# A change to a kernel

A Trainium2 kernel in raw Bass. Each change is traced through the code before it is run; then its result is given, and at the end why.

## The inputs

From the reference program:

~~~python
kernel_name = 'mk_metaformer_d4_conv_nchw256_r4_2789e0'
~~~

The reference program's inputs, by name, type and shape:

~~~text
x: float32 [4, 64, 16, 16]
L0_conv_W: float32 [64, 64]
L0_conv_b: float32 [64]
L0_ffn_Wr: float32 [64, 8]
L0_ffn_br: float32 [8]
L0_ffn_W1: float32 [8, 64, 128]
L0_ffn_b1: float32 [8, 128]
L0_ffn_W2: float32 [8, 128, 64]
L0_ffn_b2: float32 [8, 64]
L0_ffn_gamma: float32 [64]
L0_ffn_beta: float32 [64]
L1_conv_w1: float32 [64, 64, 1, 1]
L1_conv_b1: float32 [64]
L1_conv_w3: float32 [64, 64, 3, 3]
L1_conv_b3: float32 [64]
L1_conv_w5: float32 [64, 64, 5, 5]
L1_conv_b5: float32 [64]
L1_conv_wq: float32 [32, 64, 1, 1]
L1_conv_bq: float32 [32]
L1_conv_wk: float32 [32, 64, 1, 1]
L1_conv_bk: float32 [32]
L1_conv_wv: float32 [64, 64, 1, 1]
L1_conv_bv: float32 [64]
L1_conv_sigma: float32 []
L1_conv_ca_w1: float32 [4, 64, 1, 1]
L1_conv_ca_w2: float32 [64, 4, 1, 1]
L1_conv_sa_w: float32 [1, 2, 7, 7]
L1_conv_tail_w: float32 [64, 128, 1, 1]
L1_conv_tail_b: float32 [64]
L1_ffn_Wg: float32 [64, 8]
L1_ffn_bg: float32 [8]
L1_ffn_W1: float32 [8, 64, 256]
L1_ffn_b1: float32 [8, 256]
L1_ffn_W2: float32 [8, 256, 64]
L1_ffn_b2: float32 [8, 64]
L2_conv_conv_w: float32 [64, 256]
L2_conv_gamma: float32 [64]
L2_conv_beta: float32 [64]
L2_ffn_gate_w: float32 [64, 8]
L2_ffn_gate_b: float32 [8]
L2_ffn_W1: float32 [8, 64, 128]
L2_ffn_b1: float32 [8, 128]
L2_ffn_W2: float32 [8, 128, 64]
L2_ffn_b2: float32 [8, 64]
L3_conv_Wk: float32 [64, 64]
L3_conv_bk: float32 [64]
L3_conv_Wq: float32 [64, 64]
L3_conv_bq: float32 [64]
L3_conv_Wv: float32 [64, 64]
L3_conv_bv: float32 [64]
L3_conv_Wr: float32 [64, 64]
L3_conv_br: float32 [64]
L3_conv_w_dw: float32 [64, 2]
L3_ffn_gate_w: float32 [64, 8]
L3_ffn_gate_b: float32 [8]
L3_ffn_W1: float32 [8, 64, 128]
L3_ffn_b1: float32 [8, 128]
L3_ffn_W2: float32 [8, 128, 64]
L3_ffn_b2: float32 [8, 64]
~~~

## The kernel

This version passes the check below. Parts that the changes do not touch are left out, as marked.

~~~python
import math
import numpy as np
import concourse.bass as bass
from concourse import mybir
from contextlib import ExitStack
BATCH, CH, SIDE = 4, 64, 16
PIX = SIDE * SIDE
HALVES, INNER = 2, BATCH // 2
PART = HALVES * CH
PART_SCALE = 1024.0
COLS = INNER * PIX
TILES = COLS // 128
EXPERTS, TOP_K = 8, 2
HIDDEN = [128, 256, 128, 128]
# ... lines 15 to 17 left out
LN_EPS = [1e-6, 1e-5, 1e-5, 1e-6, 1e-5, 1e-6, 1e-5, 1e-6, 1e-5]
# ... lines 19 to 34 left out
        at, spans[pack] = 0, {}
# ... lines 36 to 40 left out
def metaformer(nc, a):
    F32, F16, BF16 = mybir.dt.float32, mybir.dt.float16, mybir.dt.bfloat16
    ALU, ACT, AX = mybir.AluOpType, mybir.ActivationFunctionType, mybir.AxisListType.X
    mm, tr = nc.tensor.matmul, nc.tensor.transpose
    act = nc.scalar.activation
    V, G = nc.vector, nc.gpsimd
    SPANS, WIDTHS = pack_plan()
    with ExitStack() as ctx:
        def sb(name, shape, dt=F32):
            return ctx.enter_context(nc.sbuf_tensor(name, shape, dt))
# ... lines 51 to 53 left out
        bank = [both[i // 2][:, (i % 2) * 512:(i % 2 + 1) * 512] for i in range(4)]
# ... lines 55 to 60 left out
        w2 = [sb(f"w2_{l}", [128, EXPERTS * CH * HIDDEN[l] // 128]) for l in range(4)]
# ... lines 62 to 73 left out
        normed = 3 * [sb(f"normed{k}", [PART, COLS]) for k in range(3)]
        x = [x_in] + (3 * [sb(f"x{k}", [PART, COLS]) for k in range(3)])[:8]
        split_x = [sb(f"split_x{h}", [128, COLS], F16) for h in range(HALVES)]
        padded = [sb(f"padded{h}", [128, INNER * PAD_SIDE * PAD_SIDE], F16) for h in range(HALVES)]
        hidden = [sb(f"hidden{i}", [128, 2 * COLS]) for i in range(3)]
        idle_work = sb("idle_work", [128, 512], BF16)
        last_wide = sb("last_wide", [PART, COLS])
        rest = sb("rest", [PART, COLS])
        term = [sb(f"term{i}", [PART, COLS]) for i in range(3)]
        total = sb("total", [PART, COLS])
        def P(p, name):
            o, w = SPANS[p][name]
            return pack[p][:, o:o + w]
        def chunk(t, j):
            return t[:, j * PIX:(j + 1) * PIX]
        def tile(t, i):
            return t[:, i * 128:(i + 1) * 128]
# ... lines 91 to 98 stand in the diff
            q_max q_ps q_sb qc_ps qc_sb qk_done qk_lin qk_sb qk_sq route_exp route_logits route_logits0
            route_parts routed route_rows route_shift route_transposed sa_in sa_map sa_ps small_loaded
            split_act split_lo split_pool tail toeplitz_loaded tok_a tok_d tok_ps v3_ps v3_rows
            v_hi v_lo v_rows v_rows_ps vtok vtok_ps w1_loaded0 w1_loaded1 w1_loaded2 w1_loaded3
            w1_split0 w1_split1 w1_split2 w1_split3 w2_loaded0 w2_loaded1 w2_loaded2 w2_loaded3 x_loaded
            x_ready y_ps z_ps z_rows""".split()
        S = {n: sem(n) for n in names}
        block = ctx.enter_context(nc.Block())
        @block.sync
        def _(sp):
            sp.dma_start(x_in[:, :], a["x"]).then_inc(S["x_loaded"], 16)
            sp.dma_start(pack["l0"][:, :], a["pack_l0"]).then_inc(S["l0_loaded"], 16)
            sp.dma_start(stage[0][:, :], a["w1_0"]).then_inc(S["w1_loaded0"], 16)
            sp.dma_start(w2[0][:, :], a["w2_0"]).then_inc(S["w2_loaded0"], 16)
# ... lines 113 to 116 left out
            sp.dma_start(w2[1][:, :], a["w2_1"]).then_inc(S["w2_loaded1"], 16)
            sp.dma_start(toeplitz[:, :], a["toeplitz"]).then_inc(S["toeplitz_loaded"], 16)
            sp.dma_start(pack["l2"][:, :], a["pack_l2"]).then_inc(S["l2_loaded"], 16)
            sp.dma_start(gauss[:, :], a["gauss"]).then_inc(S["gauss_loaded"], 16)
            for l in (2, 3):
                sp.dma_start(stage[l][:, :], a[f"w1_{l}"]).then_inc(S[f"w1_loaded{l}"], 16)
                sp.dma_start(w2[l][:, :], a[f"w2_{l}"]).then_inc(S[f"w2_loaded{l}"], 16)
# ... lines 124 to 132 left out
        ekey, query, qtok = mixer[0], mixer[1], mixer[2:6]
        usum = sb("usum", [128, INNER])
        ones = sb("ones", [128, 128])
        routed = sb("routed", [128, INNER * 16])
        l0 = {n: sb(f"l0_{n}", [128, 32]) for n in "logit shifted prob scaled shifted2 prob2 shifted3 first second".split()}
# ... lines 138 to 143 stand in the diff
        rt = {n: sb(f"rt_{n}", [128, 64]) for n in "logit shifted exp eq r oh1 rest oh2 mask picked weight rem less inverse".split()}
        rs_ = {n: sb(f"rts_{n}", [128, 8]) for n in "peak at peak2 sum inv".split()}
        parts = sb("parts", [128, TILES * 128], F16)
        rows = sb("rows", [128, COLS], F16)
# ... lines 148 to 152 left out
        L = [sb(f"L{h}", [96, COLS]) for h in range(2)]
# ... lines 154 to 170 left out
        spare = [buf[:, i * COLS:(i + 1) * COLS] for buf in hidden for i in range(2)]
        elev, lap = spare[0:3], spare[3:5]
        spare = [buf[:, i * COLS:(i + 1) * COLS] for buf in (relu_sim, sq_sim) for i in range(4)]
        y_sb = spare
# ... lines 175 to 177 left out
        mix_bd = sb("mix_bd", [128, 256])
        att_exp = sb("att_exp", [128, 6 * 64])
        att_peak, att_bias, att_z, att_inv = (sb(f"att_{n}", [128, 6]) for n in "peak bias z inv".split())
        mix_sum = sb("mix_sum", [128, 128])
# ... lines 182 to 189 stand in the diff
            return ap.rearrange("p (y x) -> p y x", x=SIDE)
        pads = [padded[h][:, :].rearrange("p (b y x) -> p b y x", b=INNER, y=PAD_SIDE) for h in range(2)]
        def spread_to(ap, n):
            g = ap.shape[1]
            return ap.unsqueeze(2).broadcast_to([ap.shape[0], g, n])
        def repeat(ap, n):
            return ap.unsqueeze(1).broadcast_to([ap.shape[0], n, ap.shape[1]])
        def g8(ap):
            return ap.rearrange("p (g e) -> p g e", e=8)
        class Steps:
            def __init__(self, eng, name):
                self.eng, self.sem, self.n = eng, S[name], 0
            def mark(self, ins):
                ins.then_inc(self.sem, 1)
                self.n += 1
                return self.n
            def link(self, ins):
                self.mark(ins)
                self.eng.wait_ge(self.sem, self.n)
        def x_count(k, j):
            return 2 * (k - 1) + j + 1
        fc_of = [h // 128 for h in HIDDEN]
# ... lines 212 to 218 stand in the diff
        NORM_TAIL = [5, 2, 4, 4, 0, 4, 1, 4, 1]
# ... lines 220 to 225 stand in the diff
                cols = out.shape[-1]
                for _ in range(n):
                    mm(out, idle_work[:, 0:128], idle_work[:, 0:cols], start=True, stop=True)
            def center(k, j, src, ready):
                ready(j)
                mm(bank[4 + j][:, 0:PIX], P("first", "center"), chunk(src, j), start=True, stop=True)\
                    .then_inc(S["ln_centered"], 1)
            def average(k, j):
                pe.wait_ge(S["ln_squared"], 2 * k + j + 1)
                mm(bank[6 + j][:, 0:PIX], P("first", "average"), chunk(squares, j), start=True, stop=True)\
# ... lines 236 to 240 left out
            def norm(k, src, ready):
                for j in range(INNER):
                    center(k, j, src, ready)
                averages(k)
            def x_ready(k):
                return lambda j: pe.wait_ge(S["x_ready"], x_count(k, j))
            def experts(l, k):
                fc, base = fc_of[l], unit_base[l]
# ... lines 249 to 262 left out
                def up_straight(u, j):
                    e, f = divmod(u, fc)
                    at = e * HIDDEN[l] + f * 128
# ... lines 266 to 273 left out
                def up_split(u):
                    e, f = divmod(u, fc)
                    at = e * HIDDEN[l] + f * 128
                    pe.wait_ge(S["moe_gelu"], base + u - 1)
                    if u == STRAIGHT:
                        pe.wait_ge(S[f"w1_split{l}"], 2)
                        pe.wait_ge(S["split_lo"], 4 * l + 4)
                        pe.wait_ge(S["split_act"], l + 1)
                        pe.wait_ge(S["split_pool"], 3 * l + 3)
# ... lines 283 to 289 left out
                def spread(e):
                    at, r = e // 2 * 128, slice(64 * (e % 2), 64 * (e % 2) + 32)
                    mm(bank[6 + e % 2][:, :], select[r, at:at + 128], rows[r, :], start=True, stop=True)\
                        .then_inc(S["moe_wide"], 1)
                def wide_pair(p):
                    if p == 0:
                        pe.wait_ge(S["route_rows"], l)
                    else:
                        pe.wait_ge(S["moe_term"], (NE - 1) * (l - 1) + 2 * p)
                    spread(2 * p)
                    spread(2 * p + 1)
                def wide_late(e):
                    pe.wait_ge(S["moe_term"], (NE - 1) * (l - 1) + e - 1)
                    spread(e)
                def wides(u, after_down):
                    if l == 0:
                        return
                    for p in range(NE // 2 - 1):
                        if pair_at(p) == u and (fc > 1) == after_down:
                            wide_pair(p)
# ... lines 310 to 318 stand in the diff
                    for n, cut in enumerate((slice(0, PIX), slice(PIX, 2 * PIX)) if by_chunk else (slice(0, 512),)):
                        out = last_y[n] if by_chunk else bank[4 + e % 2]
                        for h in range(HALVES):
                            last = mm(out[64 * h:64 * h + 64, cut], w2[l][:, (f * NE + e) * CH:(f * NE + e + 1) * CH],
                                      hidden[v % 3][:, h * 512 + cut.start:h * 512 + cut.stop],
                                      start=f == 0, stop=f == fc - 1)
                        if by_chunk and n == 0 and f == fc - 1:
                            last.then_inc(S["moe_y_first"], 1)
                    last.then_inc(S["moe_y"], 1)
# ... lines 328 to 361 left out
            pe.wait_ge(S["idle_work_zero"], 1)
            busy(11, bank[0][:, :])
            pe.wait_ge(S["first_loaded"], 16)
            norm(0, x[0], lambda j: pe.wait_ge(S["x_loaded"], 16))
            for j in range(INNER):
                pe.wait_ge(S["l0_xn"], j + 1)
                for h in range(HALVES):
                    for m in range(2):
                        at = j * PIX + m * 128
                        last = mm(bank[2 * j + h][:, m * PIX:(m + 1) * PIX], unit[64 * h:64 * h + 64, at:at + 128],
                                  chunk(unit, j)[64 * h:64 * h + 64, :], start=True, stop=True)
                    last.then_inc(S["l0_sim"], 1)
                if j == 0:
                    pe.wait_ge(S["l0_loaded"], 16)
                pe.wait_ge(S["ln_out"], j + 1)
                for i in (2 * j, 2 * j + 1):
                    last = mm(tile(bank[(4, 7)[j]], i), tile(normed[0], i), P("l0", "W"), start=True, stop=True)
                last.then_inc(S["l0_t"], 1)
            busy(2, bank[5][:, :])
            for j in range(INNER):
                pe.wait_ge(S["l0_t_rows"], j + 1)
                pe.wait_ge(S["l0_simsq"], 2 * j + 2)
                for m in range(2):
                    for h in range(HALVES):
                        at = (2 * j + m) * 128 + 64 * h
                        last = mm(bank[5 + j][64 * h:64 * h + 64, 0:PIX], t_rows[:, at:at + 64],
                                  sq_sim[:, (2 * j + h) * 512 + m * PIX:(2 * j + h) * 512 + (m + 1) * PIX],
                                  start=m == 0, stop=m == 1)
                last.then_inc(S["l0_mixed"], 1)
                if j == 0:
# ... lines 392 to 398 stand in the diff
                average(3, j)
            busy(NORM_TAIL[3], bank[0][:, :])
            image = lambda ap: ap.rearrange("p (y x) -> p y x", x=SIDE)
            def queries_keys(j):
                pe.wait_ge(S["l1_loaded"], 16)
                pe.wait_ge(S["conv_out"], j + 1)
                for h in range(HALVES):
                    last = mm(qk_ps[j][64 * h:64 * h + 64, 0:PIX], P("l1", f"qk{h}"), chunk(O, j), start=True, stop=True)
                last.then_inc(S["qk_done"], 1)
            def channel_hidden(j):
                pe.wait_ge(S["ca_in"], j + 1)
                pe.wait_ge(S["ca_top"], j + 1)
                mm(gate_ps[j][0:8, 0:2], P("l1", "ca1"), stats[:, 2 * j:2 * j + 2], start=True, stop=True)\
                    .then_inc(S["ca_h"], 1)
            def channel_gates(j):
                pe.wait_ge(S["small_loaded"], 48)
                pe.wait_ge(S["ca_r"], j + 1)
                mm(gate_ps[j][:, 0:1], ca2[0:8, :], ca_in[:, j:j + 1], start=True, stop=True).then_inc(S["ca_s"], 1)
# ... lines 417 to 424 left out
            def distances(j):
# ... lines 426 to 428 left out
                for h in range(HALVES):
                    for m in range(2):
                        at = j * PIX + m * 128
# ... lines 432 to 434 left out
            def gated_tokens(j):
                pe.wait_ge(S["gated_c"], j + 1)
                for m in range(2):
                    last = tr(tile(gate_ps[j], m), tile(gated, 2 * j + m), P("l0", "identity"))
                last.then_inc(S["c_tok"], 1)
            def spatial_gates(j):
                pe.wait_ge(S["toeplitz_loaded"], 16)
                pe.wait_ge(S["sa_in"], 2 * j + 2)
                for c in range(2):
                    for n in range(2):
                        for h in range(HALVES):
                            at = 8 * j + 4 * c + 2 * n + h
# ... lines 447 to 450 left out
            def attend(j, rows_=range(4)):
                pe.wait_ge(S["v_rows"], j + 1)
                pe.wait_ge(S["attn"], 2 * j + 2)
                for r in rows_:
                    for m in range(2):
                        for h in range(HALVES):
                            i = 2 * j + h
                            at = i * 512 + m * PIX + r
# ... lines 459 to 552 left out
                last = tr(tile(bank[3], i), tile(U, i), P("l0", "identity"))
# ... lines 554 to 570 left out
                    last = tr(tile(bank[b], i), tile(src, i), P("l0", "identity"))
# ... lines 572 to 587 left out
            for j in range(INNER):
                for n in range(2):
                    for h in range(HALVES):
                        at = (2 * j + n) * 128 + 64 * h
# ... lines 592 to 596 left out
            for j in range(INNER):
                for v, (en, ln) in enumerate((("e0", "v"), ("e1", "l1"), ("e2", "l2"))):
                    for n in range(2):
                        for h in range(HALVES):
                            at = (2 * j + n) * 128 + 64 * h
# ... lines 602 to 612 left out
                last = tr(tile(bank[1], i), tile(qtok[3], i), P("l0", "identity"))
# ... lines 614 to 623 left out
        def _(sc):
            sc.dma_start(pack["first"][:, :], a["pack_first"]).then_inc(S["first_loaded"], 16)
            nc.scalar.preload_act_table_set(ROOTS)
            st = Steps(sc, "act_chain")
            def square(k, j):
                sc.wait_ge(S["ln_centered"], 2 * k + j + 1)
                act(chunk(squares, j), bank[4 + j][:, 0:PIX], ACT.Square).then_inc(S["ln_squared"], 1)
            def inverse_deviation(k, j):
                sc.wait_ge(S["ln_variance"], 2 * k + j + 1)
                act(chunk(rstd, j), bank[6 + j][:, 0:PIX], ACT.Abs_reciprocal_sqrt,
                    bias=P("first", "eps6" if LN_EPS[k] == 1e-6 else "eps5")).then_inc(S["ln_rstd"], 1)
            def norm(k):
                for j in range(INNER):
                    square(k, j)
                for j in range(INNER):
                    inverse_deviation(k, j)
            def split(k, l):
                sc.wait_ge(S["ln_out"], 2 * k + 1)
                act(chunk(split_x[0], 0)[0:64, :], chunk(normed[k], 0)[0:64, :], ACT.Copy).then_inc(S["split_act"], 1)
                nc.scalar.preload_act_table_set("gelu_and_others")
            def tanh_half(out, in_):
                return act(out, in_, ACT.Tanh, scale=0.5)
            def experts(l, between):
                fc, base = fc_of[l], unit_base[l]
                for u in range(NE * fc):
                    e, f = divmod(u, fc)
                    if u >= 3:
                        sc.wait_ge(S["moe_y"], base + u - 2)
# ... lines 652 to 665 stand in the diff
                    act(last_wide[:, :], bank[7][:, :], ACT.Copy).then_inc(S["last_wide"], 1)
                nc.scalar.preload_act_table_set(ROOTS)
            def route_exp(l):
                def step(u):
                    if u == 0:
                        sc.wait_ge(S["route_shift"], l)
                        tanh_half(rt["exp"][:, :], rt["shifted"][:, :]).then_inc(S["route_exp"], 1)
                return step
            sc.wait_ge(S["first_loaded"], 16)
            for j in range(INNER):
                square(0, j)
            for j in range(INNER):
                sc.wait_ge(S["l0_q"], j + 1)
                act(chunk(rnorm, j), chunk(qnorm, j), ACT.Abs_reciprocal_sqrt, scale=float(CH << 10))\
                    .then_inc(S["l0_rn"], 1)
            for j in range(INNER):
                inverse_deviation(0, j)
            for i in range(BATCH):
                sc.wait_ge(S["l0_sim"], i + 1)
                act(relu_sim[:, i * 512:(i + 1) * 512], bank[i][:, :], ACT.Relu).then_inc(S["l0_relu"], 1)
            sc.wait_ge(S["w1_loaded0"], 16)
            act(w1_hi[0][:, :], stage[0][:, :], ACT.Copy).then_inc(S["w1_split0"], 1)
            norm(1)
            split(1, 0)
            def image_routing(u):
                if u in (0, 2):
                    n = (0, 2).index(u)
# ... lines 693 to 701 stand in the diff
            inverse_deviation(3, 0)
            square(3, 1)
            for j in range(INNER):
                if j:
                    inverse_deviation(3, 1)
                sc.wait_ge(S["ln_out"], 2 * 3 + j + 1)
                for h in range(HALVES):
                    act(pads[h][64 * h:64 * h + 64, j, 2:2 + SIDE, 2:2 + SIDE],
                        grid(chunk(normed[3], j)[64 * h:64 * h + 64, :]), ACT.Copy).then_inc(S["v_hi"], 1)
            nc.scalar.preload_act_table_set(EXPS)
            sc.wait_ge(S["pool_setup"], SETUP)
            def similarities(j):
                sc.wait_ge(S["neg_scale"], 1)
                marks = []
                for i in (2 * j, 2 * j + 1):
                    sc.wait_ge(S["dist"], i + 1)
                    cut = slice(i * 512, (i + 1) * 512)
                    marks.append(st.mark(act(simil[:, cut], bank[4 + i][:, :], ACT.Exp, scale=neg_scale[:, 0:1])))
                for i in (2 * j, 2 * j + 1):
                    cut = slice(i * 512, (i + 1) * 512)
                    sc.wait_ge(st.sem, marks[i - 2 * j])
                    act(attn[:, cut], simil[:, cut], ACT.Exp, bias=P("first", "minus_one")).then_inc(S["attn"], 1)
            def gate_pixels(j):
                sc.wait_ge(S["sa_ps"], j + 1)
                tanh_half(chunk(sa, j), gate_ps[j][:, 0:PIX]).then_inc(S["sa_map"], 1)
            for j in range(INNER):
                sc.wait_ge(S["conv_done"], j + 1)
                act(chunk(O, j), conv_ps[j][:, 0:PIX], ACT.Identity, bias=conv_b[:, 0:1],
                    accum_out=stats[:, 2 * j:2 * j + 1]).then_inc(S["conv_out"], 1)
                sc.wait_ge(S["qk_done"], j + 1)
                act(chunk(QK, j), qk_ps[j][:, 0:PIX], ACT.Identity, bias=P("l1", "qk_b")).then_inc(S["qk_sb"], 1)
                sc.wait_ge(S["qk_sb"], j + 1)
                for h in range(HALVES):
# ... lines 735 to 738 left out
                    if h == 0:
                        sc.wait_ge(S["ca_s"], j + 1)
# ... lines 741 to 781 left out
            for j in range(INNER):
                sc.wait_ge(S["att_in"], j + 1)
                for v in range(3):
                    c = 3 * j + v
                    act(att_exp[:, c * 64:(c + 1) * 64], bank[6 + j][:, v * 64:(v + 1) * 64], ACT.Exp,
                        scale=iZ[:, 2 + c:3 + c], bias=att_bias[:, c:c + 1], accum_out=att_z[:, c:c + 1])\
# ... lines 788 to 795 left out
        def _(ve):
            st = Steps(ve, "dve_chain")
            TT, TS, STT = V.tensor_tensor, V.tensor_scalar, V.scalar_tensor_tensor
            def rmax(out, in_):
                return V.tensor_reduce(out, in_, AX, ALU.max)
            def rsum(out, in_):
                return V.tensor_reduce(out, in_, AX, ALU.add)
# ... lines 803 to 805 left out
            def norm(k):
                for j in range(INNER):
                    norm_chunk(k, j)
            def split_low(k, l, j):
                for h in ((0, 1), (1, 0))[j]:
                    if (j, h) == (0, 0):
                        ve.wait_ge(S["split_act"], l + 1)
                    else:
                        ve.wait_ge(S["split_pool"], 3 * l + 1 + (j and 2 - h))
                    here, other = slice(64 * h, 64 * h + 64), slice(64 - 64 * h, 128 - 64 * h)
                    TT(chunk(split_x[h], j)[other, :], chunk(normed[k], j)[here, :], chunk(split_x[h], j)[here, :],
                       ALU.subtract).then_inc(S["split_lo"], 1)
            def first_at_peak(below, n, rank, out):
                c = lambda name: rt[name][:, 0:n]
                s = lambda name: rs_[name][:, 0:n // 8]
                st.link(STT(c("r"), below, 0.0, rank[:, 0:n], ALU.is_equal, ALU.mult))
                st.link(rmax(s("at"), g8(c("r"))))
                st.link(TT(g8(out), g8(c("r")), spread_to(s("at"), 8), ALU.is_equal))
            def without_first(values, n):
                st.link(STT(rt["rest"][:, 0:n], rt["oh1"][:, 0:n], -3e38, values, ALU.mult, ALU.add))
                st.link(rmax(rs_["peak2"][:, 0:n // 8], g8(rt["rest"][:, 0:n])))
# ... lines 827 to 830 left out
            def route(k, l):
# ... lines 832 to 840 left out
                rank, oh1, oh2, rest = P("l0", "rank"), rt["oh1"][:, :], rt["oh2"][:, :], rt["rest"][:, :]
# ... lines 842 to 910 left out
            def weights_lo(l):
                ve.wait_ge(S[f"w1_split{l}"], 1)
                TT(w1_lo[l][:, :], stage[l][:, :], w1_hi[l][:, :], ALU.subtract).then_inc(S[f"w1_split{l}"], 1)
            for j in range(INNER):
                ve.wait_ge(S["ln_variance"], j + 1)
                TS(chunk(qnorm, j), bank[6 + j][:, 0:PIX], 1e-16 / CH * LN_EPS[0], None, ALU.max).then_inc(S["l0_q"], 1)
            for j in range(INNER):
                ve.wait_ge(S["l0_rn"], j + 1)
                STT(chunk(unit, j), bank[4 + j][:, 0:PIX], 32.0, chunk(rnorm, j), ALU.mult, ALU.mult)\
                    .then_inc(S["l0_xn"], 1)
            norm(0)
            def squared(i):
                ve.wait_ge(S["l0_relu"], i + 1)
                cut = slice(i * 512, (i + 1) * 512)
                TT(sq_sim[:, cut], bank[i][:, :], relu_sim[:, cut], ALU.mult).then_inc(S["l0_simsq"], 1)
            def rows_with_bias(j):
                ve.wait_ge(S["l0_t"], j + 1)
                by_group = lambda t: chunk(t, j).rearrange("p (g c) -> p g c", c=64)
                TT(by_group(t_rows), by_group(bank[(4, 7)[j]]), repeat(P("l0", "b_row"), 4), ALU.add).then_inc(S["l0_t_rows"], 1)
            ve.wait_ge(S["l0_loaded"], 16)
# ... lines 931 to 934 left out
            for j in range(INNER):
                ve.wait_ge(S["l0_mixed"], j + 1)
                TT(chunk(x[1], j), bank[5 + j][:, 0:PIX], chunk(x[0], j), ALU.add).then_inc(S["x_ready"], 1)
            weights_lo(0)
            for j in range(INNER):
                ve.wait_ge(S["ln_rstd"], 2 * 1 + j + 1)
                STT(chunk(normed[1], j), bank[4 + j][:, 0:PIX], 1.0, chunk(rstd, j), ALU.mult, ALU.mult,
                    accum_out=usum[:, j:j + 1]).then_inc(S["ln_out"], 1)
                ve.wait_ge(S["ln_out"], 2 * 1 + j + 1)
                TS(routed[:, j * 16:(j + 1) * 16], P("l0", "router"), usum[:, j:j + 1], None, ALU.mult)\
                    .then_inc(S["routed"], 1)
            split_low(1, 0, 0)
            ve.wait_ge(S["route_logits0"], 1)
            s4 = lambda name: l0_small[name][:, 0:4]
            c4 = lambda name: g8(l0[name][:, :])
# ... lines 950 to 980 stand in the diff
            st.link(TT(g8(rt["oh2"][:, 0:32]), g8(r4), spread_to(rs_["at"][:, 0:4], 8), ALU.is_equal))
            ve.wait_ge(S["l0_exp"], 3)
            st.link(TS(s4("half"), s4("tanh"), 0.5, None, ALU.mult))
# ... lines 984 to 1015 stand in the diff
            for j in range(INNER):
                norm_chunk(2, j)
                ve.wait_ge(S["ln_out"], 2 * 2 + j + 1)
                STT(chunk(x[2], j), chunk(normed[2], j), P("l0", "gamma"), chunk(x1_beta, j), ALU.mult, ALU.add)\
                    .then_inc(S["x_ready"], 1)
            ve.wait_ge(S["borders_zero"], 2)
            for j in range(INNER):
                norm_chunk(3, j)
                for h in range(HALVES):
                    ve.wait_ge(S["v_hi"], 2 * j + h + 1)
                    here, other = slice(64 * h, 64 * h + 64), slice(64 - 64 * h, 128 - 64 * h)
                    win = lambda rows_: pads[h][rows_, j, 2:2 + SIDE, 2:2 + SIDE]
                    TT(win(other), grid(chunk(normed[3], j)[here, :]), win(here), ALU.subtract).then_inc(S["v_lo"], 1)
            ve.wait_ge(S["l1_loaded"], 16)
            st.link(TS(neg_scale[:, :], P("l1", "sigma"), P("l1", "sigma"), -2.0, ALU.mult, ALU.mult))
            V.reciprocal(neg_scale[:, :], neg_scale[:, :]).then_inc(S["neg_scale"], 1)
            weights_hi(1)
            weights_lo(1)
            def gate_channels(j):
# ... lines 1035 to 1037 left out
                rmax(top, chunk(O, j)).then_inc(S["ca_top"], 1)
                TS(mean, mean, 1.0 / PIX, None, ALU.mult).then_inc(S["ca_in"], 1)
# ... lines 1040 to 1044 left out
                for h in range(HALVES):
                    V.tensor_copy(chunk(R[h], j)[0:32, :], chunk(QK, j)[64 * h:64 * h + 32, :]).then_inc(S["qk_lin"], 1)
# ... lines 1047 to 1050 left out
                TS(chunk(gated, j), chunk(O, j), gate, None, ALU.mult).then_inc(S["gated_c"], 1)
# ... lines 1052 to 1180 left out
            for j in range(INNER):
# ... lines 1182 to 1186 left out
                mine = mix_sum[:, j * 64:(j + 1) * 64]
# ... lines 1188 to 1203 left out
        def _(po):
# ... lines 1205 to 1219 left out
            po.wait_ge(S["l1_loaded"], 16)
            G.tensor_tensor(sig2[:, :], P("l1", "cb1"), P("l1", "cb3"), ALU.add).then_inc(S["pool_chain"], 1)
            po.wait_ge(S["pool_chain"], 1)
            setup.link(G.tensor_tensor(conv_b[:, :], sig2[:, :], P("l1", "cb5"), ALU.add))
            setup.link(G.tensor_scalar(P("l1", "tail0"), P("l1", "tail0"), 0.5, None, ALU.mult))
            po.wait_ge(S["conv_loaded"], 48)
# ... lines 1226 to 1230 left out
            po.wait_ge(S["pool_chain"], 4)
            G.tensor_tensor(taps[:, 2, 2, :], taps[:, 2, 2, :], conv1[:, :], ALU.add).then_inc(S["pool_chain"], 1)
            po.wait_ge(S["pool_chain"], 5)
            G.tensor_copy(conv_hi[:, :], conv5[:, :]).then_inc(S["conv_split"], 1)
# ... lines 1235 to 1237 left out
            def corner_parts():
                po.wait_ge(S["l2_loaded"], 16)
                G.tensor_tensor(part[0], w[0], w[1], ALU.add).then_inc(S["corner_w"], 1)
                G.tensor_tensor(part[1], w[0], w[1], ALU.subtract).then_inc(S["corner_w"], 1)
                G.tensor_tensor(part[2], w[1], w[0], ALU.subtract).then_inc(S["corner_w"], 1)
            def corners_01():
                po.wait_ge(S["corner_w"], 3)
                G.tensor_tensor(corner[0], part[0], w[2], ALU.add).then_inc(S["corner_w"], 1)
                G.tensor_tensor(corner[1], part[1], w[2], ALU.subtract).then_inc(S["corner_w"], 1)
            def corners_23():
                G.tensor_tensor(corner[2], part[2], w[2], ALU.subtract).then_inc(S["corner_w"], 1)
                G.tensor_tensor(corner[3], w[2], part[0], ALU.subtract).then_inc(S["corner_w"], 1)
            def gated_recall():
                po.wait_ge(S["l3_loaded"], 16)
                G.tensor_tensor(bias_out[:, :], P("l3", "br"), P("l3", "dw0"), ALU.mult).then_inc(S["pool_setup"], 1)
                G.tensor_tensor(wr_scaled[:, :], P("l3", "wr"), P("l3", "dw0_row"), ALU.mult)\
                    .then_inc(S["pool_setup"], 1)
            def split(k, l):
                for j, h in ((0, 1), (1, 1), (1, 0)):
# ... lines 1257 to 1286 stand in the diff
                    if e:
                        po.wait_ge(S["moe_total"], before + e)
                    po.wait_ge(S["moe_term"], (NE - 1) * (l - 1) + e + 1)
                    G.tensor_tensor(total[:, :], (total if e else x[2 * l + 1])[:, :], term[e % 3][:, :], ALU.add)\
                        .then_inc(S["moe_total"], 1)
                    for work in between[e:e + 1]:
# ... lines 1293 to 1299 stand in the diff
            accumulate(2)
            g64 = lambda t: t.rearrange("p (g c) -> p g c", c=64)
            po.wait_ge(S["q_max"], 1)
            G.tensor_tensor(g64(qtok[1][:, :]), g64(qtok[0][:, :]), spread_to(qs[:, 0:8], 64), ALU.subtract)\
                .then_inc(S["q_in"], 1)
            po.wait_ge(S["q_exp"], 1)
            po.wait_ge(S["q_inv"], 1)
            G.tensor_tensor(g64(qtok[3][:, :]), g64(qtok[2][:, :]), spread_to(qs[:, 16:24], 64), ALU.mult)\
# ... lines 1308 to 1343 left out
def _doubling():
    line = np.zeros((SIDE // 2, SIDE))
    for to in range(SIDE):
        near, other = to // 2, to // 2 + (1 if to % 2 else -1)
# ... lines 1348 to 1351 left out
def kernel(**inputs):
# ... lines 1353 to 1363 left out
    vals["l0"] = {"identity": eye, "W": _both_halves(v["L0_conv_W"].T), "b_row": _row(v["L0_conv_b"]),
                  "router": _both_halves(v["L0_ffn_Wr"]), "router_b": _row(v["L0_ffn_br"]),
                  "gamma": _column(v["L0_ffn_gamma"]), "beta": _column(v["L0_ffn_beta"]),
                  "rank": _row(np.tile(np.arange(8, 0, -1), 8))}
# ... lines 1368 to 1391 left out
    for l in range(4):
# ... lines 1393 to 1397 left out
        w2 = v[f"L{l}_ffn_W2"].reshape(EXPERTS, f // 128, 128, 64)
# ... lines 1399 to 1418 left out
    at = np.arange(SIDE)[:, None] - np.arange(SIDE)[None, :] + 15
# ... lines 1420 to 1432 left out
~~~

## The check

Each version is built for the chip and then run in the instruction-level simulator with its race detector on. The run must end, and the outputs must be finite and agree with the reference within bounds. A version can fail by a data race, a semaphore race, a deadlock, NaN or inf, wrong values, a read of memory that it has not written, or a refusal by the build. The simulator fills memory that was never written with NaN and refuses most reads of bytes that still belong to an earlier tile.

## Change 1, to the kernel above

~~~diff
--- before.py
+++ after.py
@@ -91,8 +91,8 @@
         names = """act_chain ao_ps att_exp att_in att_ps attn bn_ab bn_out bn_ps bn_rstd bn_stats bn_var
             borders_zero c_tok ca_e ca_h ca_in ca_r ca_s ca_top cbam_done conv_done conv_loaded
             conv_out conv_split corner_w ctx_ps ctx_sb dist dve_chain e_key e_lev field_bias final_ps
-            first_loaded gated_c gauss_loaded idle_work_zero k_ps l0_exp l0_exp_in l0_loaded l0_mixed
-            l0_part l0_q l0_relu l0_rn l0_sim l0_simsq l0_t l0_t_rows l0_term l0_weight l0_xn
+            first_loaded gated_c gauss_loaded idle_work_zero k_ps l0_exp l0_exp_in l0_first l0_base l0_b2s l0_loaded l0_mixed
+            l0_q l0_relu l0_rn l0_sim l0_simsq l0_t l0_t_rows l0_term l0_w2s l0_w2s_pool l0_weight l0_xn
             l1_loaded l2_loaded l3_loaded lap_ps lap_sb last_wide ln_centered ln_out ln_rstd ln_squared
             ln_variance mix_ps mix_w moe_gelu moe_hidden moe_term moe_total moe_wide moe_y
             moe_y_first moe_y_sb neg_scale nonlocal_in ones_set out_stored pool_chain pool_setup q_exp q_in q_inv
@@ -138,6 +138,7 @@
         l0_small = {n: sb(f"l0s_{n}", [128, 8]) for n in "peak sum inv load scale peak2 sum2 inv2 peak3 behind tanh half".split()}
         l0_weight = sb("l0_weight", [128, INNER * EXPERTS])
         l0_b2s = sb("l0_b2s", [128, INNER])
+        l0_b2w = sb("l0_b2w", [128, INNER * 4])
         relu_sim = sb("relu_sim", [128, BATCH * 512])
         sq_sim = sb("sq_sim", [128, BATCH * 512])
         x1_beta = sb("x1_beta", [PART, COLS])
@@ -182,8 +183,9 @@
         wr_scaled = sb("wr_scaled", [128, 64])
         bias_out = sb("bias_out", [128, 1])
         SETUP = 9
-        L0_ON_POOL = 1
-        L0_POOL_STEPS = 2 + 2 * L0_ON_POOL
+        L0_KEPT = 4
+        w2_scaled = [buf[:, i * 256:(i + 1) * 256] for buf in (rest, last_wide) for i in range(2)]
+        l0_image = l0["logit"]
         ROOTS, EXPS = "abs_reciprocal_sqrt_and_small", "exp_and_others"
         NE = EXPERTS
         def grid(ap):
@@ -212,7 +214,7 @@
         unit_base = [sum(NE * fc_of[i] for i in range(l)) for l in range(4)]
         LN_FFN = [1, 4, 6, 8]
         def y_kept(l):
-            return (NE - 1) + (NE - 2) * (l - 1) if l else 0
+            return L0_KEPT + (NE - 2) * (l - 1) if l else 0
         TRANSPOSE_AT = 3
         STRAIGHT = 2
         SUM_ON_POOL = 5
@@ -220,6 +222,11 @@
         conv_ps, qk_ps, gate_ps = (bank[0], bank[2]), (bank[1], bank[6]), (bank[3], bank[2])
         tail_ps = (bank[3], bank[7])
         last_y = (bank[4 + (NE - 1) % 2], bank[0])
+        def scaled_w2(eng, e):
+            images = l0_image[:, :].rearrange("p (g e) -> p g e", e=8)[:, :, e:e + 1]
+            by_image = w2_scaled[e - L0_KEPT].rearrange("p (g c) -> p g c", c=CH)
+            return eng.tensor_tensor(by_image, w2[0][:, e * CH:(e + 1) * CH].unsqueeze(1).broadcast_to([128, 4, CH]),
+                                     images.broadcast_to([128, 4, CH]), ALU.mult)
         @block.tensor
         def _(pe):
             def busy(n, out):
@@ -310,9 +317,26 @@
                     for e in (NE - 2, NE - 1):
                         if (fc * (e - 1) + 1 if fc > 1 else NE - 2 + (e == NE - 1)) == u and after_down:
                             wide_late(e)
+                def down_scaled(e):
+                    if e < L0_KEPT + 2:
+                        pe.wait_ge(S["l0_w2s"], e - L0_KEPT + 1)
+                    else:
+                        pe.wait_ge(S["l0_w2s_pool"], e - L0_KEPT - 1)
+                    for j in range(INNER):
+                        for h in range(HALVES):
+                            at, g = h * 512 + j * PIX, 2 * j + h
+                            last = mm(bank[6 + j][64 * h:64 * h + 64, 0:PIX],
+                                      w2_scaled[e - L0_KEPT][:, g * CH:(g + 1) * CH], hidden[e % 3][:, at:at + PIX],
+                                      start=e == L0_KEPT, stop=e == NE - 1)
+                        if j == 0 and e == NE - 1:
+                            last.then_inc(S["l0_first"], 1)
+                    last.then_inc(S["moe_y"], 1)
                 def down(v):
                     e, f = divmod(v, fc)
                     pe.wait_ge(S["moe_gelu"], base + v + 1)
+                    if l == 0 and e >= L0_KEPT:
+                        down_scaled(e)
+                        return
                     if f == 0 and e >= 2:
                         pe.wait_ge(S["moe_y_sb"], y_kept(l) + e - 1)
                     by_chunk = l and e == NE - 1
@@ -392,7 +416,7 @@
                     busy(2, bank[6][:, :])
             norm(1, x[1], x_ready(1))
             experts(0, 1)
-            norm(2, total, lambda j: pe.wait_ge(S["l0_term"], 2 * (NE - 1 - L0_ON_POOL) + j + 1))
+            norm(2, total, lambda j: pe.wait_ge(S["l0_term"], 2 * L0_KEPT + j + 1))
             for j in range(INNER):
                 center(3, j, x[2], x_ready(2))
                 busy(2, bank[0][:, :])
@@ -652,14 +676,14 @@
                     sc.wait_ge(S["moe_hidden"], base + u + 1)
                     act(hidden[u % 3][:, :], both[u % 2][:, :], ACT.Gelu,
                         bias=P(f"l{l}", "e_b1")[:, e * fc + f:e * fc + f + 1]).then_inc(S["moe_gelu"], 1)
-                    if l or u == 0:
+                    if l or u in (0, 2):
                         between(u)
                     e = u // fc - 1
-                    if u and u % fc == 0 and (l == 0 or e < NE - 2):
+                    if u and u % fc == 0 and e < (NE - 2 if l else L0_KEPT):
                         sc.wait_ge(S["moe_y"], base + u)
                         act(y_sb[e], bank[4 + e % 2][:, :], ACT.Identity, bias=P(f"l{l}", "e_b2")[:, e:e + 1])\
                             .then_inc(S["moe_y_sb"], 1)
-                    if l == 0 and u:
+                    if l == 0 and u in (3, 5):
                         between(u)
                 if l:
                     sc.wait_ge(S["moe_wide"], NE * l)
@@ -693,9 +717,14 @@
                     sc.wait_ge(S["l0_exp_in"], n + 1)
                     a_in, a_out = (("shifted", "prob"), ("shifted2", "prob2"))[n]
                     tanh_half(l0[a_out][:, :], l0[a_in][:, :]).then_inc(S["l0_exp"], 1)
-                elif u == 4:
+                elif u == 3:
                     sc.wait_ge(S["l0_exp_in"], 3)
                     tanh_half(l0_small["tanh"][:, 0:4], l0_small["behind"][:, 0:4]).then_inc(S["l0_exp"], 1)
+                elif u == 5:
+                    sc.wait_ge(S["l0_b2s"], 2)
+                    for j in range(INNER):
+                        act(chunk(term[0], j), chunk(normed[1], j), ACT.Identity, bias=l0_b2s[:, j:j + 1])\
+                            .then_inc(S["l0_base"], 1)
             experts(0, image_routing)
             norm(2)
             square(3, 0)
@@ -950,31 +979,27 @@
             st.link(STT(c4("logit"), g8(bank[7][:, 0:32]), 1.0 / PIX, repeat(P("l0", "router_b"), 4), ALU.mult, ALU.add))
             st.link(rmax(s4("peak"), c4("logit")))
             TT(c4("shifted"), c4("logit"), spread_to(s4("peak"), 8), ALU.subtract).then_inc(S["l0_exp_in"], 1)
-            split_low(1, 0, 1)
             ve.wait_ge(S["l0_exp"], 1)
             exp_of(l0["prob"][:, :], 32)
             st.link(rsum(s4("sum"), c4("prob")))
             st.link(V.reciprocal(s4("inv"), s4("sum")))
             st.link(TT(c4("prob"), c4("prob"), spread_to(s4("inv"), 8), ALU.mult))
             st.link(rsum(l0_small["load"][:, :], l0["prob"][:, :].rearrange("p (g e) -> p e g", e=8)))
-            st.link(TS(l0_small["load"][:, :], l0_small["load"][:, :], float(PIX), 1e-30, ALU.mult, ALU.max))
+            capacity = float(math.ceil(BATCH * PIX * 1.25 / NE))
+            st.link(TS(l0_small["load"][:, :], l0_small["load"][:, :], PIX / capacity, 1.0, ALU.mult, ALU.max))
             st.link(V.reciprocal(l0_small["scale"][:, :], l0_small["load"][:, :]))
-            capacity = float(math.ceil(BATCH * PIX * 1.25 / NE))
-            st.link(TS(l0_small["scale"][:, :], l0_small["scale"][:, :], capacity, 1.0, ALU.mult, ALU.min))
             st.link(TT(c4("scaled"), c4("prob"), repeat(l0_small["scale"][:, :], 4), ALU.mult))
             st.link(rmax(s4("peak2"), c4("scaled")))
             TT(c4("shifted2"), c4("scaled"), spread_to(s4("peak2"), 8), ALU.subtract).then_inc(S["l0_exp_in"], 1)
+            first_at_peak(l0["shifted2"][:, :], 32, P("l0", "rank"), rt["oh1"][:, 0:32])
             ve.wait_ge(S["l0_exp"], 2)
             exp_of(l0["prob2"][:, :], 32)
-            st.link(rsum(s4("sum2"), c4("prob2")))
-            st.link(V.reciprocal(s4("inv2"), s4("sum2")))
-            st.link(TT(c4("prob2"), c4("prob2"), spread_to(s4("inv2"), 8), ALU.mult))
-            st.link(rmax(s4("peak3"), c4("prob2")))
-            st.link(TT(c4("shifted3"), c4("prob2"), spread_to(s4("peak3"), 8), ALU.subtract))
+            st.mark(rsum(s4("sum2"), c4("prob2")))
+            st.link(STT(rt["rest"][:, 0:32], rt["oh1"][:, 0:32], -3e38, l0["prob2"][:, :], ALU.mult, ALU.add))
+            st.mark(V.reciprocal(s4("inv2"), s4("sum2")))
+            st.link(rmax(rs_["peak2"][:, 0:4], g8(rt["rest"][:, 0:32])))
+            STT(s4("behind"), rs_["peak2"][:, 0:4], -1.0, s4("inv2"), ALU.add, ALU.mult).then_inc(S["l0_exp_in"], 1)
             rank4, eq4, r4 = (t[:, 0:32] for t in (P("l0", "rank"), rt["eq"], rt["r"]))
-            first_at_peak(l0["shifted3"][:, :], 32, P("l0", "rank"), rt["oh1"][:, 0:32])
-            without_first(l0["prob2"][:, :], 32)
-            TT(s4("behind"), rs_["peak2"][:, 0:4], s4("peak3"), ALU.subtract).then_inc(S["l0_exp_in"], 1)
             st.link(TT(g8(eq4), g8(rt["rest"][:, 0:32]), spread_to(rs_["peak2"][:, 0:4], 8), ALU.is_equal))
             st.link(TT(r4, eq4, rank4, ALU.mult))
             st.link(rmax(rs_["at"][:, 0:4], g8(r4)))
@@ -984,32 +1009,39 @@
             half = spread_to(s4("half"), 8)
             st.mark(STT(c4("second"), half, 0.5, g8(rt["oh2"][:, 0:32]), ALU.add, ALU.mult))
             st.link(STT(c4("first"), half, 0.5, g8(rt["oh1"][:, 0:32]), ALU.subtract, ALU.mult))
+            TT(l0_image[:, :], l0["second"][:, :], l0["first"][:, :], ALU.subtract).then_inc(S["l0_weight"], 1)
+            ve.wait_ge(S["l0_weight"], 1)
+            ve.wait_ge(S["w2_loaded0"], 16)
+            for e in (L0_KEPT, L0_KEPT + 1):
+                scaled_w2(V, e).then_inc(S["l0_w2s"], 1)
             for h in range(HALVES):
                 r = slice(64 * h, 64 * h + 64)
-                mine = [l0[name][r, :].rearrange("p (b h e) -> p b h e", b=INNER, h=2)[:, :, h, :]
-                        for name in ("second", "first")]
-                TT(g8(l0_weight[r, :]), *mine, ALU.subtract).then_inc(S["l0_weight"], 1)
-            ve.wait_ge(S["l0_weight"], 2)
+                V.tensor_copy(g8(l0_weight[r, :]), l0_image[r, :].rearrange("p (b h e) -> p b h e", b=INNER, h=2)[:, :, h, :])\
+                    .then_inc(S["l0_weight"], 1)
+            ve.wait_ge(S["l0_weight"], 3)
+            folded = lambda t: t.rearrange("p (b e) -> p b e", b=INNER)
+            TT(folded(l0_b2w[:, :]), g8(l0_weight[:, :])[:, :, L0_KEPT:NE], repeat(P("l0", "e_b2")[:, L0_KEPT:NE], INNER),
+               ALU.mult).then_inc(S["l0_b2s"], 1)
+            ve.wait_ge(S["l0_b2s"], 1)
+            rsum(l0_b2s[:, :], folded(l0_b2w[:, :])).then_inc(S["l0_b2s"], 1)
             weight = lambda e, j: l0_weight[:, j * 8 + e:j * 8 + e + 1]
-            for e in range(L0_ON_POOL, NE):
-                if e < NE - 1:
-                    ve.wait_ge(S["moe_y_sb"], e + 1)
+            x1b = st.mark(TS(x1_beta[:, :], x[1][:, :], P("l0", "beta"), None, ALU.add))
+            for e in range(L0_KEPT):
+                ve.wait_ge(S["moe_y_sb"], e + 1)
+                for j in range(INNER):
+                    if e:
+                        ve.wait_ge(S["l0_term"], 2 * (e - 1) + j + 1)
+                    else:
+                        ve.wait_ge(S["l0_base"], j + 1)
+                    STT(chunk(total, j), chunk(y_sb[e], j), weight(e, j), chunk(total if e else term[0], j),
+                        ALU.mult, ALU.add).then_inc(S["l0_term"], 1)
+            for j in range(INNER):
+                if j == 0:
+                    ve.wait_ge(S["l0_first"], 1)
                 else:
                     ve.wait_ge(S["moe_y"], NE)
-                for j in range(INNER):
-                    if e == L0_ON_POOL:
-                        TS(chunk(total, j), chunk(y_sb[e], j), weight(e, j), None, ALU.mult).then_inc(S["l0_term"], 1)
-                        continue
-                    if e == NE - 1:
-                        ve.wait_ge(S["l0_part"], INNER * L0_POOL_STEPS - INNER + j + 1)
-                        ve.wait_ge(S["l0_term"], 2 * (e - 1 - L0_ON_POOL) + j + 1)
-                        st.link(TT(chunk(total, j), chunk(total, j), chunk(term[0], j), ALU.add))
-                    else:
-                        ve.wait_ge(S["l0_term"], 2 * (e - 1 - L0_ON_POOL) + j + 1)
-                    y = y_sb[e] if e < NE - 1 else bank[4 + e % 2]
-                    STT(chunk(total, j), chunk(y, j), weight(e, j), chunk(total, j), ALU.mult, ALU.add)\
-                        .then_inc(S["l0_term"], 1)
-            x1b = st.mark(TS(x1_beta[:, :], x[1][:, :], P("l0", "beta"), None, ALU.add))
+                ve.wait_ge(S["l0_term"], 2 * (L0_KEPT - 1) + j + 1)
+                TT(chunk(total, j), bank[6 + j][:, 0:PIX], chunk(total, j), ALU.add).then_inc(S["l0_term"], 1)
             ve.wait_ge(S["conv_split"], 1)
             TT(conv_lo[:, :], conv5[:, :], conv_hi[:, :], ALU.subtract).then_inc(S["conv_split"], 1)
             ve.wait_ge(st.sem, x1b)
@@ -1257,30 +1289,17 @@
                     po.wait_ge(S["ln_out"], 2 * k + j + 1)
                     r = slice(64 * h, 64 * h + 64)
                     G.tensor_copy(chunk(split_x[h], j)[r, :], chunk(normed[k], j)[r, :]).then_inc(S["split_pool"], 1)
-            def l0_part():
-                po.wait_ge(S["l0_weight"], 2)
-                steps = 0
-                for j in range(INNER):
-                    G.tensor_tensor(l0_b2s[:, j:j + 1], l0_weight[:, j * 8 + NE - 1:j * 8 + NE],
-                                    P("l0", "e_b2")[:, NE - 1:NE], ALU.mult).then_inc(S["l0_part"], 1)
-                steps += INNER
-                for j in range(INNER):
-                    po.wait_ge(S["l0_part"], j + 1)
-                    G.tensor_scalar(chunk(term[0], j), chunk(normed[1], j), l0_b2s[:, j:j + 1], None, ALU.add)\
-                        .then_inc(S["l0_part"], 1)
-                for e in range(L0_ON_POOL):
-                    po.wait_ge(S["moe_y_sb"], e + 1)
-                    for j in range(INNER):
-                        po.wait_ge(S["l0_part"], steps + j + 1)
-                        G.tensor_tensor(chunk(term[1], j), chunk(y_sb[e], j),
-                                        l0_weight[:, j * 8 + e:j * 8 + e + 1].broadcast_to([128, PIX]), ALU.mult)\
-                            .then_inc(S["l0_part"], 1)
-                    steps += INNER
-                    for j in range(INNER):
-                        po.wait_ge(S["l0_part"], steps + j + 1)
-                        G.tensor_tensor(chunk(term[0], j), chunk(term[0], j), chunk(term[1], j), ALU.add)\
-                            .then_inc(S["l0_part"], 1)
-                    steps += INNER
+            def split_low(k, l):
+                po.wait_ge(S["split_pool"], 3 * l + 3)
+                for h in (1, 0):
+                    here, other = slice(64 * h, 64 * h + 64), slice(64 - 64 * h, 128 - 64 * h)
+                    G.tensor_tensor(chunk(split_x[h], 1)[other, :], chunk(normed[k], 1)[here, :],
+                                    chunk(split_x[h], 1)[here, :], ALU.subtract).then_inc(S["split_lo"], 1)
+            def scale_w2():
+                po.wait_ge(S["l0_weight"], 1)
+                po.wait_ge(S["w2_loaded0"], 16)
+                for e in (L0_KEPT + 2, L0_KEPT + 3):
+                    scaled_w2(G, e).then_inc(S["l0_w2s_pool"], 1)
             def accumulate(l, between=()):
                 before = SUM_ON_POOL * (l - 1)
                 for e in range(SUM_ON_POOL):
@@ -1293,7 +1312,8 @@
                         work()
             po.wait_ge(S["conv_split"], 1)
             split(1, 0)
-            l0_part()
+            split_low(1, 0)
+            scale_w2()
             split(4, 1)
             accumulate(1, (corner_parts, corners_01, corners_23, gated_recall))
             split(6, 2)
~~~

### Trace

1. Hunks in order.
 - Names: `l0_part` goes; `l0_first l0_base l0_b2s l0_w2s l0_w2s_pool` arrive.
 - `l0_b2w` [128, 8] is added, 32 bytes per partition.
 - `L0_KEPT = 4`; `w2_scaled` aliases halves of `rest` and `last_wide`; `l0_image` aliases `l0["logit"]`.
 - `y_kept` starts from 4 instead of 7.
 - `scaled_w2` multiplies a w2 slice by four image weights.
 - `down_scaled` accumulates experts 4..7 into banks 6 and 7.
 - `norm(2)` waits `l0_term` 9 and 10.
 - ACT evacuates only experts 0..3, and `between` runs at u = 0, 2, 3, 5; u=5 writes `term[0]`.
 - DVE routing is shortened, and the combination is rebuilt.
 - Pool loses `l0_part` and gains `split_low` and `scale_w2`.

2. `moe_y_sb` counts. Layer 0 has fc=1; the evacuation runs for u=1..4, e=0..3, giving 4 increments. PE `down(2)` waits 1 and `down(3)` waits 2; from e=4 on, `down_scaled` returns before that wait. `y_kept(1)` = 4, `y_kept(2)` = 10: layer 1 adds 6 (e < NE-2). The counts agree.

3. Can ACT block PE for ever now that `between(2)` precedes the evacuation of e=1? At u=2 ACT waits `l0_exp_in` 2. DVE gives that after `l0_exp` 1, which ACT raised at u=0, and after `route_logits0`. The passing code already waited `l0_exp_in` 1 at u=0 before any evacuation, so the logits do not need the evacuation of e=1. At u=3 ACT waits `l0_exp_in` 3, which needs only `l0_exp` 2. At u=5 it waits `l0_b2s` 2, reached by DVE after `l0_exp` 3 and `w2_loaded0`; no later ACT work is needed. No cycle.

4. PE side: `down(4)` waits `moe_gelu` 5 and `l0_w2s` 1; `down(5)` waits 2; `down(6)` and `down(7)` wait `l0_w2s_pool` 1 and 2. Pool reaches `scale_w2` after its own splits and `l0_weight` 1. DVE waits on `l0_base` only after raising `l0_w2s` twice and `l0_weight` and `l0_b2s` in full. These waits can all be met.

5. `split_lo` now has two producers: DVE `split_low(1, 0, 0)` gives 2, Pool gives 2. Could a partial mix satisfy PE? `pe.wait_ge(S["split_lo"], 4 * l + 4)` is 4, the entire layer-0 total, so all four must be present; layer 1's next four depend on PE's layer-0 results. Any wait in the left-out lines cannot be examined.

6. Pool `split_low` data. It reads `split_x[h]` chunk 1 `[here]`, written by Pool's (1,1) and (1,0), and waits `split_pool` 3, so the Trainium skill's GPSIMD engine page warning, that consecutive Pool instructions do not order different cores, is respected. `normed[1]` chunk 1 was awaited through `ln_out` in `split(1, 0)`. It writes the `[other]` half of chunk 1; DVE writes `[other]` of chunk 0; ACT writes chunk 0. Disjoint.

7. Is that instruction legal? Both inputs start on the same partition, 64 or 0, and the output starts on the other half; F32 minus F16 into F16, all in SBUF. The skill describes each core working on its own 16 partitions, and does not say whether a Pool output may start elsewhere. No printed line shows another such Pool operand. This remains a residual risk rather than a fault.

8. PSUM banks 6 and 7. Earlier readers: ACT `inverse_deviation(1, j)` reads bank 6+j, DVE waited `ln_rstd` for it; DVE reads `bank[7][:, 0:32]` for the logits. Both precede `l0_w2s` 1, which PE awaits before the first write. Layer 0 `up` goes to `both[u % 2]`, banks 0..3, and `wides` returns when l == 0. PE lines 328 to 361 are left out.

9. Accumulation flags. For j, h the output is bank 6+j, partitions 64h..64h+63: two quadrants each, four disjoint regions. The PSUM page limits a `first_mm` clear to the bank times the quadrants written, so `start=e == L0_KEPT` for h=1 leaves h=0's bits alone. Experts 5, 6, 7 add. Shapes: lhsT [128, 64], moving [128, 256], output [64, 256].

10. Final reads. DVE j=0 waits `l0_first` 1, attached to the h=1 matmul of j=0, e=7; matmuls complete in order, so all of bank 6 is final while PE works on bank 7. For j=1 it waits `moe_y` 8. `norm(2)` centers wait `l0_term` 8+j+1; four experts times two give 8, the two final adds give 9 and 10. `average(2, j)` rewrites bank 6+j only after the square of that center, hence after DVE read it. Bank 4+j is rewritten after `moe_y_sb` 4 was consumed.

11. Scaled weights. `l0_image` is written after `shifted` read the logits (DVE went through `l0_exp` 1 since). `scaled_w2` gives [128, 4, 64] from w2[0] columns e*64, matching the ordinary layout at fc=1, and image column g*8+e. PE uses g = 2j+h, the same `(b h e)` order as `l0_weight`. DVE writes `rest` halves for e=4, 5; Pool writes `last_wide` halves for e=6, 7. The printed later writer of `last_wide` is in layer l>0, long after `moe_y` 8.

12. Bias and base. `l0_b2w` is [128, 2, 4], multiplied after `l0_weight` 3, reduced to [128, 2] after `l0_b2s` 1. ACT adds it to `normed[1]` into `term[0]`; DVE waits `l0_base` j+1 before reading. Experts 0..3 carry their b2 through the evacuation. The weighted sum is complete. The chain e=1..3 waits 2(e-1)+j+1, each its own chunk's previous write.

13. Routing arithmetic. max(load*PIX/cap, 1) inverted equals min(cap/(load*PIX), 1). The peak is taken where `shifted2` is 0; exponentials there are 1, so (second - 1) * inv2 is the normalised difference. The `mark` on `sum2` is covered by the next `link`, whose count includes it; `inv2` likewise by the `rmax` link. `oh1` now lives across `exp_of`, whose body is left out; its names `less` and `inverse` exist separately, so nothing printed shows an overwrite.

14. Removed waits: DVE's `l0_part` wait is replaced by `l0_base`. The moved `x1b` mark still has its later `ve.wait_ge(st.sem, x1b)`. Each DVE STT or TT has at most one PSUM tensor.

15. Weighing: no ordering hole, miscount or uninitialised read appears. The riskiest new access is PE's accumulation in banks 6 and 7 followed by DVE's early read, closed by `l0_first`, `moe_y` and the `l0_term` waits. Doubt stays on Pool's partition-shifted output and the unseen `experts` lines. The forecast is a pass.

Verdict before the run: it passes the check (chance of passing: 80 in 100).

### Result

The version failed with a data race.

~~~text
RaceCondition: Single-core race (core 0)
READ(l0_shifted2) without proper synchronization with prior op WRITE(l0_shifted2) which is DVE instruction #38, but this READ is only synchronized with DVE instructions through #37.
Prior Instruction I-1627 : DVE TensorTensor wait:S[dve_chain]>=14 out=[dt.float32@l0_shifted2_set:[[32, 128], [1, 32]]] in=[dt.float32@l0_scaled_set:[[32, 128], [1, 32]], dt.float32@l0s_peak2_set:[[8, 128], [1, 4], [0, 8]]] op=AluOpType.subtract  update:S[l0_exp_in]++1
Current Instruction I-1628 : DVE TensorScalarPtr out=[dt.float32@rt_r_set:[[64, 128], [1, 32]]] in=[dt.float32@l0_shifted2_set:[[32, 128], [1, 32]], 0, dt.float32@pack_l0_set+362:[[426, 128], [1, 32]]] op0=AluOpType.is_equal reverse0=False op1=AluOpType.mult reverse1=False apply_transpose=False is_tensor_scalar_addr=False is_scalar_tensor_tensor=True is_tensor_tensor_scan=False negate_second_output=False  update:S[dve_chain]++1
~~~

## Trying a fix

The message says DVE writes `l0_shifted2` in instruction #38 and the next DVE instruction reads it, with DVE ordered only through #37. The writer is the `shifted2` subtraction, which raises `l0_exp_in` rather than `dve_chain`. The reader is the first `STT` of `first_at_peak(l0["shifted2"][:, :], ...)`, writing `rt_r`. The writer's wait, `dve_chain` at least 14, covers its inputs and not its own output. The change set this off by placing that call directly behind the write. Formerly the call read `shifted3`, completed by `st.link`. Step 13 checked the new peak's arithmetic but not this edge. A repair must make DVE wait for the write. `l0_exp_in` counts `shifted`, `shifted2` and `behind`, so 2 is the exact count. Waiting there leaves both ACT's signal and the early peak search in place. The other new printed reads on DVE follow a link, or a wait on their producer's semaphore.

~~~diff
--- before.py
+++ after.py
@@ -992,4 +992,5 @@
             st.link(rmax(s4("peak2"), c4("scaled")))
             TT(c4("shifted2"), c4("scaled"), spread_to(s4("peak2"), 8), ALU.subtract).then_inc(S["l0_exp_in"], 1)
+            ve.wait_ge(S["l0_exp_in"], 2)
             first_at_peak(l0["shifted2"][:, :], 32, P("l0", "rank"), rt["oh1"][:, 0:32])
             ve.wait_ge(S["l0_exp"], 2)
~~~

The wait at 2 needs both earlier `l0_exp_in` increments, so the write of `shifted2` is complete before the `is_equal` reads it. Both come from DVE and need nothing later, and the third follows the wait, so no deadlock or changed count arises. The remaining risk is a second fault that this early stop hid: Pool's shifted `split_low`, the left-out body of `exp_of`, or left-out PE writes to banks 6 and 7. A pass is still likelier. Chance of passing: 78 in 100.

The patched version passed the check.

The run confirms that the added wait closes the reported race and that no second fault shows in the simulator; the patched version was not run on a chip. It cures the fault: DVE now waits for its own write. The wait gives up no printed overlap, since the next DVE line needs that value. The cause's remark on the other new DVE reads guesses for `prob2`, as the body of `exp_of` is left out.

## Why change 1 failed

The deciding rule, from the Trainium skill's VectorE page, is that queue order and the DRAIN do not make a same-engine read-after-write safe: with no semaphore between, a following op saw stale data in a measured case. Before the change only ACT read `shifted2`, behind `sc.wait_ge(S["l0_exp_in"], n + 1)`. A chip is therefore exposed, and a stale read could pick the wrong first expert; that is not run.

The trace in hindsight. Step 13 failed. It took the peak "where `shifted2` is 0" and checked the arithmetic, the marks on `sum2` and `inv2` and the life of `oh1`; it never asked what orders the write of `shifted2` before the new STT. The printed `.then_inc(S["l0_exp_in"], 1)`, followed directly by `first_at_peak` with no `ve.wait_ge`, showed it.

Step 14 listed removed waits but missed that the deleted `st.link(TT(c4("shifted3"), ...))` was what ordered the old read. Step 15's "no ordering hole" was therefore false.

The counts recomputed in steps 2, 4, 10 and 12 hold. Step 7 left Pool's partition-shifted output as a doubt; the patched version has the same operand, so the check accepts it, which settles nothing about a chip.

To carry over. When a change makes an engine read a tile that it writes itself but formerly only handed to another engine, check that a wait or an explicit drain on that same engine, between the write and the read, covers the completion of the write. The semaphore that the write itself raises is the plain choice, but any wait that is ordered after the write's completion serves. When an operand is swapped for another, compare how each was ordered (`st.link` against a bare `then_inc`).
